# A change to a kernel

A Trainium2 kernel in raw Bass. Each change is traced through the code before it is run; then its result is given, and at the end why.

## The inputs

From the reference program:

~~~python
kernel_name = 'mk_seq_preln_d1_jaxref_r8_e5b9c1'
~~~

The reference program's inputs, by name, type and shape:

~~~text
L0_attn_query: float32 [2, 1024, 128]
L0_attn_W_qkv: float32 [384, 128]
L0_attn_b_qkv: float32 [384]
L0_attn_W_out: float32 [128, 128]
L0_attn_b_out: float32 [128]
L0_attn_quantum_weights: float32 [4, 8, 8]
L0_attn_photonic_phases: float32 [16, 128]
L0_attn_entanglement_gates: float32 [3, 8, 4]
L0_attn_superposition_logits: float32 [4]
L0_ffn_gate_w: float32 [64, 128]
L0_ffn_gate_bias: float32 [64]
L0_ffn_Wg: float32 [64, 88, 128]
L0_ffn_Wu: float32 [64, 88, 128]
L0_ffn_Wd: float32 [64, 128, 88]
L0_ffn_Sg: float32 [176, 128]
L0_ffn_Su: float32 [176, 128]
L0_ffn_Sd: float32 [128, 176]
~~~

## The kernel

This version passes the check below. Parts that the changes do not touch are left out, as marked.

~~~python
from contextlib import ExitStack
import numpy as np
import concourse.bass as bass
from concourse import mybir
F32 = mybir.dt.float32
F32R = mybir.dt.float32r
U32 = mybir.dt.uint32
I32 = mybir.dt.int32
ALU = mybir.AluOpType
ACT = mybir.ActivationFunctionType
AX = mybir.AxisListType
P = 128
T, E = 2048, 128
HEADS, D, CIRC, DEPTH = 8, 16, 4, 3
CHUNK = 512
NCHUNK = T // CHUNK
S = CHUNK // P
TILES = T // P
N4 = 4
NP = P // N4
NQ = 16
NE, NI, NG, TOPG, TOPK = 64, 88, 8, 4, 8
SCALING = D ** -0.5
LN_EPS = 1e-5
PI = float(np.pi)
TWO_PI_A = 6.28125
TWO_PI_B = float((np.array([2 * np.pi - TWO_PI_A], np.float32).view(np.uint32) & np.uint32(0xFFFFF000))
                 .view(np.float32)[0])
TWO_PI_C = float(2 * np.pi - TWO_PI_A - TWO_PI_B)
ROUND = 1.5 * 2.0 ** 23
PI_SAFE = 3.1415925
TAKEN = -3.0e38
HALVES = 2
HT = TILES // HALVES
SLOTS = P * P
GROUP = 4
GROUPS = P // GROUP
G_ROWS = GROUP * P
ROWS = NE * NI
MT = ROWS // P
D_EARLY, D_STEP, UP_STEP = 24, 8, 4
UP_COL = NE * E
FRONT_COL = D_EARLY * E
W_COLS = UP_COL + 2 * ROWS
W_PARTS = 1 + (NE - D_EARLY) // D_STEP + 2 * (MT // UP_STEP)
CEIL_SHIFT = 63.5 / P
BLANKS = SLOTS * E // (P * TILES * NE)
BLANKED = (((0, 6), (6, 10), (0, 0)), ((10, 16), (16, 21), (0, 0)), ((21, 27), (27, 32), (0, 0)), ((0, 0),) * DEPTH)
A_HALF, A_PREV, A_PHASE, A_PHASE2, A_CIRC = 0, 3, 6, 7, 8
NANG = 12
class Chain:
    def __init__(self, eng, sem):
        self.eng, self.sem, self.base, self.k = eng, sem, 0, 0
    def start(self, base):
        self.base, self.k = base, 0
    def step(self, ins):
        ins.then_inc(self.sem, 1)
        self.k += 1
        return self.k
    def after(self, k):
        self.eng.wait_ge(self.sem, self.base + k)
    def link(self, ins):
        self.after(self.step(ins))
# ... lines 64 to 72 stand in the diff
def build(nc, x_d, wqkv_d, bqkv_d, wout_d, bout_d, qw_d, phase_d, gates_d, logit_d,
          gw_d, gbias_d, wpack_d, out_d):
    x_rows = x_d.rearrange("b s e -> (b s) e")
    out_rows = out_d.rearrange("b s e -> (b s) e")
    def dram(name, shape):
        return nc.dram_tensor(name, shape, F32, kind="Internal").ap()
    v_d = dram("v_rows", [T, E])
    k_d = dram("k_strips", [NCHUNK, S, HEADS, D, 2, P])
    q_d = dram("q_strips", [NCHUNK, S, 2, HEADS, D, 2, P])
    y_d = dram("y_rows", [NCHUNK, NQ, HEADS, D, P // S])
    slots_d = [dram(f"slot_rows{h}", [SLOTS, E]) for h in range(HALVES)]
    with ExitStack() as whole:
        def sem(name):
            return whole.enter_context(nc.semaphore(name))
        def keep(name, shape, dt=F32):
            return whole.enter_context(nc.sbuf_tensor(name, shape, dt))
        x = keep("x", [P, TILES, E])
        ident = keep("ident", [P, P])
        wall = keep("wall", [P, W_COLS])
        xn2 = keep("xn2", [P, TILES, E])
        rw = keep("rw", [P, TILES, NE])
        pos = keep("pos", [P, TILES, NE])
        pos8 = keep("pos8", [P, TILES, 8])
        rows8 = keep("rows8", [P, TILES * 8], U32)
        tile_col = keep("tile_col", [1, 2, HALVES * P], I32)
        groups_due = keep("groups_due", [1, NCHUNK, 8], U32)
        w_loaded, slots_filled = sem("w_loaded"), [sem(f"slots_filled{h}") for h in range(HALVES)]
        bank = [whole.enter_context(nc.psum_tensor(f"bank{n}", [P, 512], F32)) for n in range(8)]
        attention(nc, x_rows, wqkv_d, bqkv_d, wout_d, bout_d, qw_d, phase_d, gates_d, logit_d,
                  gw_d, gbias_d, v_d, k_d, q_d, y_d, wpack_d, slots_d, out_rows, wall, w_loaded, x, xn2, rw,
                  pos, pos8, rows8, tile_col, groups_due, slots_filled, ident, bank)
def attention(nc, x_rows, wqkv_d, bqkv_d, wout_d, bout_d, qw_d, phase_d, gates_d, logit_d,
              gw_d, gbias_d, v_d, k_d, q_d, y_d, wpack_d, slots_d, out_rows, wall, w_loaded, x, xn2, rw,
              pos, pos8, rows8, tile_col, groups_due, slots_filled, ident, bank):
    with ExitStack() as ctx:
        def sb(name, shape, dt=F32):
            return ctx.enter_context(nc.sbuf_tensor(name, shape, dt))
        def sem(name):
            return ctx.enter_context(nc.semaphore(name))
        front_at = [FRONT_COL]
        def front(*shape):
            n = int(np.prod(shape))
            a = front_at[0]
            front_at[0] = a + n
            assert front_at[0] <= W_COLS
            flat = wall[:, a:a + n]
            if len(shape) == 1:
                return flat
            names = "abc"[:len(shape)]
            return flat.rearrange(f"p ({' '.join(names)}) -> p {' '.join(names)}",
                                  **{k: m for k, m in zip(names, shape)})
        wqkv = front(3 * E)
        bqkv = front(3 * E)
        gwt = sb("gwt", [E, NE])
        gbias = sb("gbias", [P, NE])
        wout = sb("wout", [P, E])
        wout_in = front(E)
        bout = sb("bout", [P, E])
        qw = sb("qw", [P, CIRC])
        logit = sb("logit", [P, CIRC])
        phase = sb("phase", [P, 1])
        gates = sb("gates", [P, DEPTH, 2, 2])
        own_head = sb("own_head", [P, 1])
        shift = front(P)
        stay = front(P)
        maps = front(DEPTH, 3, P)
        ang = sb("ang", [P, 2, NANG])
        turns = sb("turns", [P, 2, NANG])
        sc = sb("sc", [P, 2, NANG])
        gain = sb("gain", [P, DEPTH, 2])
        first = sb("first", [P, 2, 2])
        ratio = sb("ratio", [P, CIRC])
        coef = sb("coef", [P, CIRC])
        coef_t = sb("coef_t", [P, CIRC])
        sup = sb("sup", [P, CIRC])
        sup_s = sb("sup_s", [P, 4])
        eps = sb("eps", [P, 2])
        tick = sb("tick", [P, 16])
        pair_sum = sb("pair_sum", [P, 48])
        pair_back = sb("pair_back", [P, 8, P])
        before = sb("before", [P, NG, NG])
# ... lines 154 to 275 left out
             "tile_e_ready", "tile_row_ps", "tile_row_ready", "last8_ready", "last1_ready", "last_ps", "due_ready"))
        sh_w = sb("sh_w", [P, 2, 3, P])
        sh_act = [sb(f"sh_act{n}", [P, CHUNK]) for n in range(2)]
        sh_hid_home = sb("sh_hid", [P, 2 * CHUNK])
        sh_hid = [sh_hid_home[:, n * CHUNK:(n + 1) * CHUNK] for n in range(2)]
        sh_loaded, sh_gate_ps, sh_up_ps, sh_silu, sh_hid_ready, sh_down_ps, sh_added = (
            sem(n) for n in ("sh_loaded", "sh_gate_ps", "sh_up_ps", "sh_silu", "sh_hid_ready", "sh_down_ps",
                             "sh_added"))
        RING, X_RING, BACK, BATCH = 4, 8, 32, 4
        LAST = HALVES * GROUPS
        EARLY, IN_TAIL = 8, 6
        slot_x = kbd_home[:, :].rearrange("p (r t e) -> p r t e", r=X_RING, t=GROUP)
        slot_xT = amp_home[:, 0:2 * G_ROWS].rearrange("p (r n) -> p r n", r=2)
        hidT = amp_home[:, 2 * G_ROWS:4 * G_ROWS].rearrange("p (r n) -> p r n", r=2)
        gate = ex_home[:, 0:2 * GROUP * NI].rearrange("p (r t c) -> p r t c", r=2, t=GROUP)
        hid = sh_hid_home[:, 0:2 * GROUP * NI].rearrange("p (r t c) -> p r t c", r=2, t=GROUP)
        slot_y = qs_home[:, :].rearrange("p (r t e) -> p r t e", r=RING, t=GROUP)
        back = vbd_home[:, :].rearrange("p (r e) -> p r e", r=BACK)
        wk = sb("wk", [P, TILES, 8])
        match = mix[:, :].rearrange("p (k e) -> p k e", k=8)
        slot_x_in = [sem(f"slot_x_in{n}") for n in range(X_RING)]
        y_out = [sem(f"slot_y_out{n}") for n in range(RING)]
        back_in = [sem(f"back_in{n}") for n in range(BACK // BATCH)]
        slot_xT_ps, slot_xT_ready, up_ps, gate_ready, hid_ready, hidT_ps, hidT_ready, down_ps, slot_y_ready = (
            sem(n) for n in ("slot_xT_ps", "slot_xT_ready", "up_ps", "gate_ready", "hid_ready", "hidT_ps",
                             "hidT_ready", "down_ps", "slot_y_ready"))
        wk_ready, added, groups_stored, stored = (sem(n) for n in ("wk_ready", "added", "groups_stored", "stored"))
        PAIRS = S * 8
        ADD_FROM = (GROUPS - 6, GROUPS + 2, 2 * GROUPS - 6, LAST + 2)
        ADD_LAG = GROUPS - 2
        SHARED = (3, 0, 1, 2)
        LAST_FREE = NCHUNK * PAIRS - PAIRS + 2
        def backward(m):
            q, k, i = m // PAIRS, 7 - m % PAIRS // S, m % S
            return q, q * S + i, k
        def xT_bank(s):
            return 0 if s < EARLY else s % 2
        def up_bank(s):
            return 2 if s < EARLY else 2 + 2 * (s % 2)
        def tiles_sync(sp):
            def rows_of(d, s):
                g = s % GROUPS
                return d[s // GROUPS][g * G_ROWS:(g + 1) * G_ROWS, :].rearrange("(p t) e -> p t e", t=GROUP)
            def load(s):
                if s % GROUPS == 0:
                    sp.wait_ge(slots_filled[s // GROUPS], 16 * HT * 8)
                if s >= X_RING:
                    sp.wait_ge(slot_xT_ps, s - X_RING + 1)
                sp.dma_start(slot_x[:, s % X_RING, :, :], rows_of(slots_d, s)).then_inc(slot_x_in[s % X_RING], 16)
            def store(s):
                sp.wait_ge(slot_y_ready, s + 1)
                sp.dma_start(rows_of(slots_d, s), slot_y[:, s % RING, :, :]).then_inc(y_out[s % RING], 16)
            def landed(s):
                sp.wait_ge(y_out[s % RING], 16 * (s // RING + 1))
                sp.sem_inc(groups_stored, 1)
            sp.wait_ge(pat_ps, NCHUNK)
            for s in range(X_RING):
                load(s)
            for s in range(LAST):
                if s + X_RING < LAST:
                    load(s + X_RING)
                store(s)
                if s >= RING - 1:
                    landed(s - RING + 1)
            for s in range(LAST - RING + 1, LAST):
                landed(s)
            for n in range(TILES):
                sp.wait_ge(added, (n // S + 1) * PAIRS - S + n % S + 1)
                if n % S == 0:
                    sp.wait_ge(sh_added, SHARED.index(n // S) + 1)
                sp.dma_start(out_rows[n * P:(n + 1) * P, :], x[:, n, :]).then_inc(stored, 16)
            sp.wait_ge(stored, 16 * TILES)
        def tiles_gpsimd(pool):
            pool.wait_ge(due_ready, 1)
            pool.wait_ge(r_ps, 2 * NCHUNK)
            for m in range(NCHUNK * PAIRS):
                q, n, k = backward(m)
                if m % PAIRS == 0:
                    _, awaited = nc.values_load_multi_w_load_instructions(
                        groups_due[0:1, q, :], engines=(mybir.EngineType.Pool,), min_val=1, max_val=LAST)
# ... lines 356 to 361 stand in the diff
                nc.gpsimd.indirect_dma_start(out=back[:, m % BACK, :], out_offset=None, in_=slots_d[q // 2][:, :],
                                             in_offset=at_k).then_inc(back_in[m % BACK // BATCH], 16)
        def tiles_scalar(act):
            a_ = nc.scalar
            def transposed(s):
                act.wait_ge(slot_xT_ps, s + 1)
                if s >= 2:
                    act.wait_ge(up_ps, 2 * (s - 1))
                a_.activation(slot_xT[:, s % 2, :], bank[xT_bank(s)][:, :], ACT.Copy).then_inc(slot_xT_ready, 1)
            def silu(s):
                for b in range(2):
                    act.wait_ge(up_ps, 2 * s + b + 1)
                    if s >= 2:
                        act.wait_ge(hid_ready, 2 * (s - 2) + b + 1)
                    src = bank[up_bank(s) + b][:, 0:4 * NI].rearrange("p (t c) -> p t c", t=2)
                    a_.activation(gate[:, s % 2, 2 * b:2 * b + 2, :], src[:, :, 0:NI], ACT.Silu).then_inc(gate_ready, 1)
            def hidden_transposed(s):
                act.wait_ge(hidT_ps, s + 1)
                if s >= 2:
                    act.wait_ge(down_ps, s - 1)
                a_.activation(hidT[0:NI, s % 2, :], bank[6][0:NI, :], ACT.Copy).then_inc(hidT_ready, 1)
            def rows_out(s):
                act.wait_ge(down_ps, s + 1)
                if s >= RING:
                    act.wait_ge(y_out[s % RING], 16 * (s // RING))
                a_.activation(slot_y[:, s % RING, :, :].rearrange("p t e -> p (t e)"), bank[7][:, :], ACT.Copy)\
                    .then_inc(slot_y_ready, 1)
            def first():
                transposed(0)
            def second():
                transposed(1)
            def others():
                silu(0)
                for s in range(1, LAST + 1):
                    if s + 1 < LAST:
                        transposed(s + 1)
                    if s < LAST:
                        silu(s)
                    hidden_transposed(s - 1)
                    if 2 <= s < EARLY + 2:
                        rows_out(s - 2)
                shared()
            def shared():
                for n in range(2 * NCHUNK):
                    act.wait_ge(sh_gate_ps, n + 1)
                    if n >= 2:
                        act.wait_ge(sh_hid_ready, n - 1)
                    a_.activation(sh_act[n % 2][0:NI, :], bank[2 * (n % 2)][0:NI, :], ACT.Silu).then_inc(sh_silu, 1)
            return first, second, others
        def tiles_vector(dve):
            v = nc.vector
            def hidden(s):
                for b in range(2):
                    dve.wait_ge(gate_ready, 2 * s + b + 1)
                    if s >= 2:
                        dve.wait_ge(hidT_ps, s - 1)
                    src = bank[up_bank(s) + b][:, 0:4 * NI].rearrange("p (t c) -> p t c", t=2)
                    v.tensor_tensor(hid[:, s % 2, 2 * b:2 * b + 2, :], gate[:, s % 2, 2 * b:2 * b + 2, :],
                                    src[:, :, NI:2 * NI], ALU.mult).then_inc(hid_ready, 1)
            def rows_out(s):
                dve.wait_ge(down_ps, s + 1)
                if s >= RING:
                    dve.wait_ge(y_out[s % RING], 16 * (s // RING))
                v.tensor_copy(slot_y[:, s % RING, :, :].rearrange("p t e -> p (t e)"), bank[7][:, :])\
                    .then_inc(slot_y_ready, 1)
            def weights_of(u):
                n = u // 4
                if n and u % 4 == 0:
                    dve.wait_ge(wk_ready, 8 * n)
                for k in range(2 * (u % 4), 2 * (u % 4) + 2):
                    v.scalar_tensor_tensor(out=match[:, k, :], in0=pos[:, n, :], scalar=pos8[:, n, k:k + 1],
                                           in1=rw[:, n, :], op0=ALU.is_equal, op1=ALU.mult,
                                           accum_out=wk[:, n, k:k + 1]).then_inc(wk_ready, 1)
            def add_back(m):
                _, n, k = backward(m)
                if m == 0:
                    dve.wait_ge(wk_ready, 8 * TILES)
                if m >= S:
                    dve.wait_ge(added, m - S + 1)
                if m == LAST_FREE:
                    dve.wait_ge(sh_added, 1)
                if m % BATCH == 0:
                    dve.wait_ge(back_in[m % BACK // BATCH], 16 * BATCH * (m // BACK + 1))
                v.scalar_tensor_tensor(out=x[:, n, :], in0=back[:, m % BACK, :], scalar=wk[:, n, k:k + 1],
# ... lines 446 to 704 left out
                down_weights(a, a + D_STEP)
            for n, (step, count) in enumerate(((dm_ready, NCHUNK), (rz_ready, NCHUNK), (pr_ready, NCHUNK * 4),
                                               (lg_ready, NCHUNK - 1), (amp_ready, NCHUNK * 4 - 2),
                                               (amp_ready, NCHUNK * 4))):
                sp.wait_ge(step, count)
                up_weights(n)
            measured(NCHUNK - 1)
            up_weights(6)
            up_weights(7)
            for n, (step, count) in enumerate(((sel_ready, NCHUNK - 1), (place_ready, NCHUNK - 1), (x1_ready, NCHUNK))):
                sp.wait_ge(step, count)
                up_weights(8 + n)
            tiles_sync(sp)
        @block.gpsimd
        def _(pool):
            c = Chain(pool, pool_s)
            g = nc.gpsimd
            g.memset(tick[:, :], 0.0).then_inc(tick_set, 1)
            c.link(g.memset(ident[:, :], 0.0))
            c.link(g.affine_select(out=ident[:, :], in_=ident[:, :], compare_op=ALU.not_equal, fill=1.0,
                                   base=0, pattern=[[-1, P]], channel_multiplier=1))
            g.memset(tick[:, 2:3], 0.0).then_inc(ident_set, 1)
            c.link(g.memset(own_head[:, :], 1.0))
            c.link(g.affine_select(out=own_head[:, :], in_=own_head[:, :], compare_op=ALU.is_gt, fill=0.0,
                                   base=(HEADS - 1) * D, pattern=[[0, 1]], channel_multiplier=-1))
            g.memset(tick[:, 3:4], 0.0).then_inc(heads_set, 1)
            c.link(g.memset(shift[:, :], 0.0))
            c.link(g.affine_select(out=shift[:, :], in_=shift[:, :], compare_op=ALU.not_equal, fill=1.0,
                                   base=-D, pattern=[[-1, P]], channel_multiplier=1))
            c.link(g.affine_select(out=stay[:, :], in_=ident[:, :], compare_op=ALU.is_ge, fill=0.0,
                                   base=-(HEADS - 1) * D, pattern=[[0, P]], channel_multiplier=1))
            c.step(g.memset(pair_sum[:, 0:16], 0.0))
            c.step(g.memset(pair_sum[:, 32:48], 0.0))
            c.link(g.memset(pair_sum[:, 16:32], 1.0))
            pv = pair_sum[:, 16:32]
            c.link(g.affine_select(out=pv, in_=pv, compare_op=ALU.is_ge, fill=0.0, base=0,
                                   pattern=[[-8, 16]], channel_multiplier=1))
            c.link(g.affine_select(out=pv, in_=pv, compare_op=ALU.is_gt, fill=0.0, base=8,
                                   pattern=[[8, 16]], channel_multiplier=-1))
            c.link(g.memset(pair_back[:, :, :], 1.0))
            c.link(g.affine_select(out=pair_back[:, :, :], in_=pair_back[:, :, :], compare_op=ALU.is_ge, fill=0.0,
                                   base=0, pattern=[[P, 8], [1, P]], channel_multiplier=-8))
            c.link(g.affine_select(out=pair_back[:, :, :], in_=pair_back[:, :, :], compare_op=ALU.is_gt, fill=0.0,
                                   base=8, pattern=[[-P, 8], [-1, P]], channel_multiplier=8))
            c.link(g.memset(circ[:, :, :], 0.0))
            cv = circ[:, :, :].rearrange("p c (q i) -> p c q i", q=4)
            for q in range(CIRC):
                c.link(g.affine_select(out=cv[:, q], in_=cv[:, q], compare_op=ALU.not_equal, fill=1.0,
                                       base=-8 * q, pattern=[[-32, 4], [-1, 8]], channel_multiplier=1))
            c.link(g.memset(before[:, :, :], 1.0))
            c.link(g.affine_select(out=before[:, :, :], in_=before[:, :, :], compare_op=ALU.is_gt, fill=0.0,
                                   base=0, pattern=[[1, NG], [-1, NG]], channel_multiplier=0))
            c.link(g.memset(eps[:, 0:1], LN_EPS))
            c.link(g.memset(eps[:, 1:2], 1e-12))
            g.memset(score[:, :, :], 0.0)
            g.memset(choice[:, :, :, :], 0.0).then_inc(consts, 1)
            for s in range(S):
                for h in range(0, HEADS, HEADS // 2):
                    ins = g.memset(kbd[:, s, h:h + HEADS // 2, :], 0.0)
            ins.then_inc(zeroed, 1)
            for n in range(0, TILES, TILES // 2):
                k = c.step(g.memset(pos[:, n:n + TILES // 2, :], 0.0))
            c.after(k)
            def blank_slots(n):
                h, a = n // BLANKS, n % BLANKS
                blank = slots_d[h].rearrange("(a p r) e -> a p (r e)", a=BLANKS, p=P)
                g.dma_start(blank[a], pos[:, :, :].rearrange("p n e -> p (n e)")).then_inc(slots_blank[h], 16)
            c.link(g.memset(ones[:, :], 1.0))
            c.link(g.memset(upper[:, :], 1.0))
            c.link(g.affine_select(out=upper[:, :], in_=upper[:, :], compare_op=ALU.is_gt, fill=0.0,
                                   base=0, pattern=[[1, P]], channel_multiplier=-1))
            g.iota(tile_i[:, :], pattern=[[0, 1]], base=0, channel_multiplier=1).then_inc(upper_set, 1)
            g.tensor_tensor(maps[:, 0, 0, :], shift[:, :], stay[:, :], ALU.add).then_inc(map0_ready, 1)
            def blanks(f, k):
                if BLANKED[f][k][0] < BLANKED[f][k][1]:
                    for w in "qk":
                        pool.wait_ge(ctrl_ready[w], f * DEPTH + k + 1)
                for n in range(*BLANKED[f][k]):
                    blank_slots(n)
            def slots_out(m):
# ... lines 785 to 791 stand in the diff
                pool.wait_ge(xn_ready, f * S + S)
                g.tensor_tensor(tick[:, 12 + f:13 + f], tick[:, 2:3], tick[:, 2:3], ALU.add)
                xi = x[:, bass.ds(f * S, S), :]
                g.tensor_tensor(xi, xi, bout[:, :].unsqueeze(1).to_broadcast([P, S, E]), ALU.add).then_inc(biased, 1)
            def stages(f=None, b=None, w=None):
                if f is not None:
                    for k in range(DEPTH):
                        blanks(f, k)
                    bias(f)
            stages(f=0)
            stages(f=1, b=0)
            for j in range(NCHUNK - 2):
                stages(f=j + 2, b=j + 1, w=j)
            for m in range(NCHUNK):
                slots_out(m)
            tiles_gpsimd(pool)
        @block.vector
        def _(dve):
            v = nc.vector
            c = Chain(dve, dve_s)
            def carry():
                v.tensor_copy(tick[:, 1:2], tick[:, 0:1])
            def moments(n, st, mv, rt, var):
                carry()
                for s in range(S):
                    k = c.step(v.bn_stats(st[:, s, :], x[:, bass.ds(n * S + s, 1), :].rearrange("p a e -> p (a e)")))
                c.after(k)
                carry()
                for s in range(S):
                    k = c.step(v.bn_aggr(mv[:, s, :], st[:, s, :]))
                c.after(k)
                v.tensor_scalar(rt[:, :], mv[:, :, 1], LN_EPS, None, ALU.add).then_inc(var, 1)
            def normalise(n, mv, rt, std, rstd, std_ready, dst, ready):
                dve.wait_ge(std_ready, n + 1)
                c.link(v.reciprocal(rstd[:, :], std[:, :]))
                c.link(v.tensor_tensor(rt[:, :], rt[:, :], rstd[:, :], ALU.mult))
                c.link(v.tensor_tensor(rt[:, :], rt[:, :], rstd[:, :], ALU.mult))
                c.link(v.tensor_scalar(rt[:, :], rt[:, :], -0.5, 1.5, ALU.mult, ALU.add))
                c.link(v.tensor_tensor(rstd[:, :], rstd[:, :], rt[:, :], ALU.mult))
                for s in range(S):
                    to = dst[:, n * S + s, :] if dst is xn2 else dst[:, s, :]
                    v.tensor_scalar(to, x[:, bass.ds(n * S + s, 1), :].rearrange("p a e -> p (a e)"),
                                    mv[:, s, 0:1], rstd[:, s:s + 1], ALU.subtract, ALU.mult).then_inc(ready, 1)
            def project(f):
                for s in range(S):
                    dve.wait_ge(qkv_ps, f * S + s + 1)
                    v.tensor_tensor(qkv[:, s, :, :].rearrange("p h d -> p (h d)"), bank[(3, 4, 5, 2)[s]][:, 0:3 * E],
                                    bqkv[:, :], ALU.add).then_inc(qkv_ready, 1)
            def norms(f):
                dve.wait_ge(sq_ready, f + 1)
                c.link(v.tensor_reduce(ss[:, :], sq[:, :, :, :].rearrange("p s h d -> p (s h) d"), AX.X, ALU.add))
                v.tensor_scalar(ss[:, :], ss[:, :], 1e-24, None, ALU.max).then_inc(ss_ready, 1)
            def encode(f):
                dve.wait_ge(norm_ready, f + 1)
                c.link(v.reciprocal(rn[:, :], rn[:, :]))
                rnv = rn[:, :].rearrange("p (s h) -> p s h", s=S)
                for a in range(3):
                    h0 = a * HEADS
                    part = qkv[:, :, h0:h0 + HEADS, :]
                    ins = v.tensor_tensor(part, part,
                                          rnv[:, :, h0:h0 + HEADS].unsqueeze(3).to_broadcast([P, S, HEADS, D]),
                                          ALU.mult)
                    if a < 2:
                        ins.then_inc(qk_ready, 1)
                    else:
                        c.link(ins)
            def sign_values(f):
                vals = qkv[:, :, 2 * HEADS:3 * HEADS, :]
                c.link(v.tensor_reduce(vs[:, :, :], vals.rearrange("p s h d -> p s d h"), AX.X, ALU.add))
                c.link(v.tensor_scalar(vg[:, :, :], vs[:, :, :], 0.0, 2.0, ALU.is_ge, ALU.mult))
                c.link(v.tensor_scalar(vg[:, :, :], vg[:, :, :], 1.0, None, ALU.subtract))
                if has_before(f):
                    dve.wait_ge(v_stored, f * 16)
                v.tensor_tensor(vsg[:, :, :, :], vals,
                                vg[:, :, :].unsqueeze(2).to_broadcast([P, S, HEADS, D]), ALU.mult)\
                    .then_inc(vsg_ready, 1)
            def controls(f, k):
                for w in "qk":
                    dve.wait_ge(sqr_ready[w], f * (DEPTH - 1) + k)
                    v.tensor_tensor(ctrl[w][:, :], sqr[w, "x"], sqr[w, "y"], ALU.add).then_inc(ctrl_ready[w], 1)
# ... lines 872 to 990 left out
            def slots(m):
                old, tiles = m % 2, slice(m * S, (m + 1) * S)
# ... lines 993 to 996 left out
                if old:
# ... lines 998 to 1003 left out
                c.link(v.tensor_scalar(pages[:, old, :], filled[:, old, :], ROUND, None, ALU.add))
                c.link(v.tensor_scalar(pages[:, old, :], pages[:, old, :], ROUND, None, ALU.subtract))
                if old:
# ... lines 1007 to 1020 left out
                if old:
# ... lines 1022 to 1026 left out
                if old:
# ... lines 1028 to 1031 left out
            def rows_of_slots(m):
                old, tiles = m % 2, slice(m * S, (m + 1) * S)
# ... lines 1034 to 1043 left out
                v.tensor_tensor(rows8[:, m * S * 8:(m + 1) * S * 8], at_hi[:, :], at[:, :], ALU.bitwise_or)\
# ... lines 1045 to 1047 left out
                if not old:
# ... lines 1049 to 1138 left out
            def stages(f, b=None, w=None):
# ... lines 1140 to 1176 left out
                if w is not None:
                    normalise(w, mv2, rt2, stdb, rstd2, std2, xn2, xn2_ready)
# ... lines 1179 to 1222 left out
            normalise(NCHUNK - 2, mv2, rt2, stdb, rstd2, std2, xn2, xn2_ready)
# ... lines 1224 to 1233 left out
            normalise(NCHUNK - 1, mv2, rt2, stdb, rstd2, std2, xn2, xn2_ready)
# ... lines 1235 to 1390 left out
        def _(pe):
            t = nc.tensor
            def transpose_x(n, bk, src, ready, ps):
# ... lines 1394 to 1398 left out
                if src is xn2 and n == 2:
                    pe.wait_ge(place_ready, n)
                for s in range(S):
                    at = src[:, n * S + s, :] if src is xn2 else src[:, s, :]
# ... lines 1403 to 1555 left out
            def stages(f, b=None, w=None):
# ... lines 1557 to 1586 left out
                if w is not None:
                    transpose_x(w, bank[6], xn2, xn2_ready, xn2T_ps)
# ... lines 1589 to 1609 left out
            transpose_x(NCHUNK - 2, bank[5], xn2, xn2_ready, xn2T_ps)
# ... lines 1611 to 1618 left out
            transpose_x(NCHUNK - 1, bank[4], xn2, xn2_ready, xn2T_ps)
# ... lines 1620 to 1676 left out
~~~

## The check

Each version is built for the chip and then run in the instruction-level simulator with its race detector on. The run must end, and the outputs must be finite and agree with the reference within bounds. A version can fail by a data race, a semaphore race, a deadlock, NaN or inf, wrong values, a read of memory that it has not written, or a refusal by the build. The simulator fills memory that was never written with NaN and refuses most reads of bytes that still belong to an earlier tile. The race detector takes semaphore waits and drains, with what follows from them, as order. Queue order serves between TensorE's matmuls and transposes, except in the row-tile case below; on another engine it does not order a compute instruction's write after an earlier compute instruction's read, whatever the distance. It also counts as data races, when nothing orders them, two engines on one PSUM bank and 32-partition quadrant, reads included; two matmuls from different row tiles of one tiling mode into one bank and quadrant; and two Pool instructions in which different Q7 cores both read or both write the same 16 partitions, the cores being counted from each operand's start partition. A wait on an engine's compute instruction covers its earlier compute instructions. Most reads of SBUF or PSUM bytes last written under another tensor's name are refused, padding included.

## Change 1, to the kernel above

~~~diff
--- before.py
+++ after.py
@@ -64,9 +64,13 @@
 QUARTERS = ((0, 6), (2, 7), (1, 0), (3, 1))
 def has_before(n):
     return not (isinstance(n, int) and n == 0)
-def scatter(g, m, slots_d, rows8, xn2, slots_filled):
+IN_FLIGHT = 2
+def scatter(pool, g, m, slots_d, rows8, xn2, slots_filled):
     for i in range(m * S, (m + 1) * S):
         for k in range(8):
+            begun = (i - m // 2 * 2 * S) * 8 + k
+            if begun >= IN_FLIGHT:
+                pool.wait_ge(slots_filled[m // 2], 16 * (begun - IN_FLIGHT + 1))
             at_k = bass.IndirectOffsetOnAxis(ap=rows8[:, i * 8 + k:i * 8 + k + 1], axis=0)
             g.indirect_dma_start(out=slots_d[m // 2][:, :], out_offset=at_k, in_=xn2[:, i, :], in_offset=None)\
                 .then_inc(slots_filled[m // 2], 16)
@@ -356,6 +360,9 @@
                 if m % S == 0:
                     pool.wait_ge(groups_stored, awaited[k])
                     pool.nop(nofuse=True)
+                if m >= IN_FLIGHT:
+                    old = m - IN_FLIGHT
+                    pool.wait_ge(back_in[old % BACK // BATCH], 16 * (old // BACK * BATCH + old % BATCH + 1))
                 if m >= BACK:
                     pool.wait_ge(added, m - BACK + 1)
                 at_k = bass.IndirectOffsetOnAxis(ap=rows8[:, n * 8 + k:n * 8 + k + 1], axis=0)
@@ -785,7 +792,7 @@
                 if m % 2 == 0:
                     pool.wait_ge(slots_blank[m // 2], 16 * BLANKS)
                 pool.wait_ge(rows_ready, m + 1)
-                scatter(g, m, slots_d, rows8, xn2, slots_filled)
+                scatter(pool, g, m, slots_d, rows8, xn2, slots_filled)
             def bias(f):
                 if not has_before(f):
                     pool.wait_ge(tables_ready, 1)
~~~

### Trace

1. Hunks in order.
 - Hunk 1: adds `IN_FLIGHT = 2`. `scatter` gains a `pool` argument and, from `begun >= 2`, a Pool wait on `slots_filled[m // 2]` before each scatter DMA.
 - Hunk 2: in `tiles_gpsimd`, adds a Pool wait on `back_in[old % BACK // BATCH]` before each gather from m = 2.
 - Hunk 3: the caller passes `pool`.
 No buffer, bank, shape or DMA operand changes.

2. Names and legality. `pool` is the block's engine argument, and `slots_out` is nested inside that block, so the name resolves. `wait_ge` on Pool is already used throughout. In `scatter`, `S`, `m` and `k` exist, and `IN_FLIGHT` is a module constant. Nothing grows in SBUF. This closes.

3. Values of `begun`, with S = 4. m = 0 has i = 0..3, giving 0..31. m = 1 has i = 4..7, giving 32..63. m = 2 subtracts 8, so it restarts at 0 on `slots_filled[1]`. m = 3 gives 32..63. The total per semaphore is 64 DMAs, or 1024, which matches the sync wait `16 * HT * 8` = 16·8·8 = 1024.

4. Can the scatter wait hang? At begun = 2 it asks for 16 after 32 have been requested. At begun = 33 it asks for 512 with 33 DMAs issued, worth 528. At begun = 63 it asks for 992 with 1008 requested. Every target is covered by DMAs issued earlier on Pool, and those need nothing later. There is no deadlock.

5. Which increments meet the scatter wait? At begun = 2, DMAs 0 and 1 are both outstanding, each with `.then_inc(slots_filled[m // 2], 16)`. Nothing waited between them, because the guard is `begun >= IN_FLIGHT`. The wait is for 16. The Trainium skill's DMA page states that each of up to 16 engines posts its own +1, that completion is not FIFO per issuing engine, and that two DMAs in flight on one semaphore can fill each other's count. So 16 may be all of DMA 0, all of DMA 1, or a mixture.

6. Does an earlier wait or another ordering line repair this? At begun = 3 the target is 32 and DMAs 0, 1 and 2 have been issued for 48 in all. Even if the previous wait is taken to mean DMA 0, DMAs 1 and 2 compete for the step from 16 to 32. At begun = 33, DMAs 31 and 32 compete for 512. Nothing printed orders one scatter after its predecessor. Both sit on the Pool queue, but the same page says the same queue or engine does not order completions. The suspicion stands: different increments can meet the wait.

7. Did the earlier kernel have such a wait? The printed waits on `slots_filled` ask for 1024, the full total. `slots_blank` is awaited at `16 * BLANKS`, where BLANKS = 16384·128/(128·16·64) = 16. Those waits accept only the whole set, so no choice of increment exists there. The new partial waits differ in kind.

8. Gather waits. At m = 2, old = 0 and the wait is `back_in[0]` >= 16, with gathers 0 and 1 both incrementing `back_in[0]`: the same ambiguity. At m = 4, old = 2 and the target is 48 of 64 issued, so gathers 2 and 3 compete. At m = 5, old = 3 and the target is 64; gather 4 uses `back_in[1]`, so that wait takes a full set. At m = 34, old = 32 and the target is 16·(4+0+1) = 80, with gathers 32 and 33 both on `back_in[0]`. At m = 127, old = 125 and the target on `back_in[7]` is 16·(12+1+1) = 224, with 240 issued. The counts are reachable, so there is no hang, but three waits in each batch of four are partial.

9. Does the vector side still hold? `add_back` waits for `16 * BATCH * (m // BACK + 1)`: 64 in the first round and 256 in the fourth. Slot reuse still has `pool.wait_ge(added, m - BACK + 1)`. No wait was removed, so SBUF and DRAM ordering is no weaker and the data values do not change. Data race and wrong values close here.

10. Weighing. No printed data path depends on the partial waits, so memory contents stay right. The fault is in the waits themselves: each can be met by increments of either of two unordered DMAs, first in `scatter(m=0)` at begun = 2, well before the gather loop. Every schedule that issues the scatters contains it, since DMA 1 is issued with no wait on DMA 0. The forecast is a semaphore race reported on `slots_filled[0]`. The remaining doubt is whether the detector treats DMAs of one Pool queue as completing in order.

Verdict before the run: it fails with a semaphore race (chance of passing: 14 in 100).

### Result

The version failed with a semaphore race.

~~~text
SemaphoreRace: Pool (I-857) waits for semaphore $101 slots_filled0 >= 16, which can be met by Pool (I-851) (incremented it to 16) and also by Pool (I-854) (incremented it to 32): on hardware the wait may pass after either.
~~~

## Trying a fix

Step 5 found it: on `slots_filled0` the wait for 16 (I-857) accepts scatter I-851 or I-854; step 8 found its twin on `back_in`. One repair is for each wait to count every DMA issued on its semaphore, so both waits move to pair boundaries, still capping `IN_FLIGHT`.

~~~diff
--- before.py
+++ after.py
@@ -70,6 +70,6 @@
         for k in range(8):
             begun = (i - m // 2 * 2 * S) * 8 + k
-            if begun >= IN_FLIGHT:
-                pool.wait_ge(slots_filled[m // 2], 16 * (begun - IN_FLIGHT + 1))
+            if begun and begun % IN_FLIGHT == 0:
+                pool.wait_ge(slots_filled[m // 2], 16 * begun)
             at_k = bass.IndirectOffsetOnAxis(ap=rows8[:, i * 8 + k:i * 8 + k + 1], axis=0)
             g.indirect_dma_start(out=slots_d[m // 2][:, :], out_offset=at_k, in_=xn2[:, i, :], in_offset=None)\
@@ -361,6 +361,6 @@
                     pool.wait_ge(groups_stored, awaited[k])
                     pool.nop(nofuse=True)
-                if m >= IN_FLIGHT:
-                    old = m - IN_FLIGHT
+                if m and m % IN_FLIGHT == 0:
+                    old = m - 1
                     pool.wait_ge(back_in[old % BACK // BATCH], 16 * (old // BACK * BATCH + old % BATCH + 1))
                 if m >= BACK:
~~~

Scatter waits become 32, 64 up to 992, each the whole count issued so far, and later increments come after the wait. Gather waits become 32 and 64 in round one, 96 and 128 in round two; a pair never crosses a batch, since `BATCH` is 4. No target exceeds what was issued, so no deadlock is expected. The remaining risk is an existing order disturbed in left-out lines, which seems small. Chance of passing: 93 in 100.

The patched version passed the check.

The run confirms that waits at pair boundaries pass the check, though the patched version was not run on a chip. The patch cures the fault for the check. It gives up the rolling window: the third DMA now waits for both of the first two, where one was to stay outstanding. The gather hunk was not tested alone. For the scatters the limit is per semaphore, so four of them can be outstanding where `slots_filled[0]` gives way to `slots_filled[1]`.

## Why change 1 failed

A wait for at least a count is safe when each increment it did not count is ordered after the wait, or after the increments it counted. The Trainium skill's DMA page says that DMAs in flight on one semaphore can fill each other's count. Before the change, full-count waits in `load` and `add_back` protected these lines. They remain, so on a chip an early pass would only loosen the limit (not run).

On a chip. Only the checker objects to this; by the code and the pages no harm to the result on a chip follows (not run).

The trace in hindsight. Step 5 decided it, with the pair and the value that the run reported. Step 8 is false in "three waits in each batch of four are partial": the last batch, gathers 124 to 127, gets only two waits, for `old` = 124 and 125, since `m` ends at 127. Both are partial, and the other batches do have three. Step 10's doubt, whether DMAs of one Pool queue count as completing in order, is settled: the detector does not take them so. Step 8's second site was not reported, but it stands by the same rule, and the patched version has neither ambiguity.

To carry over. When a change adds a wait that caps DMAs in flight, compare its target with the total issued so far on that semaphore. If more has been issued than the target asks for and nothing orders those DMAs, different completions can meet the wait.
